# A change to a kernel

A Trainium2 kernel in raw Bass. Each change is traced through the code before it is run; then its result is given, and at the end why.

## The inputs

From the reference program:

~~~python
kernel_name = 'mk_prb_d1_jaxref_r8_12c2d6'
~~~

The reference program's inputs, by name, type and shape:

~~~text
L0_attn_hidden_states: float32 [4, 512, 512]
L0_attn_Wq: float32 [4096, 512]
L0_attn_Wk: float32 [1024, 512]
L0_attn_Wv: float32 [1024, 512]
L0_attn_Wo: float32 [512, 4096]
L0_attn_Wg: float32 [4096, 512]
L0_attn_Win: float32 [32, 512]
L0_attn_dt_bias: float32 [32]
L0_attn_A_log_bias: float32 [32]
L0_attn_gnorm_w: float32 [128]
L0_ffn_router_w: float32 [512, 16]
L0_ffn_router_b: float32 [16]
L0_ffn_router_bias: float32 [16]
L0_ffn_ew1: float32 [16, 512, 128]
L0_ffn_eb1: float32 [16, 128]
L0_ffn_ew2: float32 [16, 512, 128]
L0_ffn_eb2: float32 [16, 128]
L0_ffn_ew3: float32 [16, 128, 512]
L0_ffn_eb3: float32 [16, 512]
L0_ffn_sw1: float32 [512, 256]
L0_ffn_sb1: float32 [256]
L0_ffn_sw2: float32 [512, 256]
L0_ffn_sb2: float32 [256]
L0_ffn_sw3: float32 [256, 512]
L0_ffn_sb3: float32 [512]
~~~

## The kernel

This version passes the check below. Parts that the changes do not touch are left out, as marked.

~~~python
from contextlib import ExitStack
import numpy as np
import concourse.bass as bass
from concourse import mybir
F32 = mybir.dt.float32
F32R = mybir.dt.float32r
I32 = mybir.dt.int32
ALU = mybir.AluOpType
ACT = mybir.ActivationFunctionType
AX = mybir.AxisListType
P = 128
HID = 512
KC = HID // P
H, KV, D = 32, 8, 128
HG = H // KV
B, L = 4, 512
NCH = L // P
HALVES = 2
ROWS = B // HALVES
NT = ROWS * NCH
NTA = HALVES * NT
TOK = NT * P
E, GROUPS = 16, 4
# ... lines 24 to 27 left out
LN_EPS = 1e-5
# ... lines 29 to 35 stand in the diff
XQ = 6
CONSTS = 15
CONST_DMAS = 10
RT = E + E * E + MT
def build(nc, x, order, wq, wg, wkv, wo, wlog, dtb, alog, gnw, rb, rbias, ws1, wm, brow, b1, b2, rtab, cos, sin,
          gdram, xnd, xts, coefd, rld, bdram, slotmap, part, osd, out):
    ctx = ExitStack()
    with ctx:
        place = {}
        def sb(name, shape, dt=F32):
# ... lines 46 to 48 left out
        def as_f32(name):
            offset, shape = place[name]
            return nc.alloc_sbuf_tensor_at(name + "_f32", shape, F32, offset=offset)
        def pb(name):
            return ctx.enter_context(nc.psum_tensor(name, [P, 512], F32))
        gate = sb("gate", [P, HG, 512])
        yb = sb("yb", [P, NCH, 512])
# ... lines 56 to 61 left out
        coef = sb("coef", [P, 4, NT, H])
# ... lines 63 to 74 left out
        wgh = sb("wgh", [P, KC, 512], F32R)
        wgl = sb("wgl", [P, KC, 512], F32R)
        woh = sb("woh", [P, HG, 512], F32R)
        wol = sb("wol", [P, HG, 512], F32R)
        wkvh = sb("wkvh", [P, KC, 256], F32R)
        wkvl = sb("wkvl", [P, KC, 256], F32R)
        stage = sb("stage", [P, 2, 512])
        qh = sb("qh", [P, HG, 512], F32R)
        ql = sb("ql", [P, HG, 512], F32R)
        kh = sb("kh", [P, 512], F32R)
        kl = sb("kl", [P, 512], F32R)
        knh = sb("knh", [P, 3, P], F32R)
        knl = sb("knl", [P, 3, P], F32R)
        vh = sb("vh", [P, 512], F32R)
# ... lines 89 to 91 left out
        t2 = sb("t2", [P, 2, 512])
        y2 = sb("y2", [P, 512])
        rs = sb("rs", [P, NCH, 512])
        zh = sb("zh", [P, 512], F32R)
        zl = sb("zl", [P, 512], F32R)
        gbc = sb("gbc", [P, 2, 512])
        gm = sb("gm", [P, 2, 512])
        wfh = sb("wfh", [P, 512], F32R)
        wfl = sb("wfl", [P, 512], F32R)
        st = sb("st", [P, 512])
        sth = sb("sth", [P, 512], F32R)
        stl = sb("stl", [P, 512], F32R)
        vwh = sb("vwh", [P, 512], F32R)
        vwl = sb("vwl", [P, 512], F32R)
        cosb = sb("cosb", [P, 512])
        sinb = sb("sinb", [P, 512])
        ones = sb("ones", [P, P])
        ident = sb("ident", [P, P])
        upper = sb("upper", [P, P])
# ... lines 111 to 113 left out
        dtbb = sb("dtbb", [P, H])
        nA = sb("nA", [P, H])
        rbb = sb("rbb", [P, E])
# ... lines 117 to 120 left out
        rstd = sb("rstd", [P, NTA])
        lneps = sb("lneps", [P, 1])
        rmseps = sb("rmseps", [P, 1])
        one = sb("one", [P, 1])
        def flat(t):
# ... lines 126 to 140 stand in the diff
        shift = zhf[:, 192:192 + NTA]
# ... lines 142 to 154 stand in the diff
            return gate[:, t - NT, :] if t < NT + 4 else yb[:, t - NT - 4, :]
        def xt_group(g):
            if g < NT // 4:
                ts = slice(g * L, (g + 1) * L)
# ... lines 159 to 192 left out
        HH = [kh[:], vh[:], zh[:], wfh[:]]
        HL = [kl[:], vl[:], zl[:], wfl[:]]
        FW = [(wqfh, wqfl), (wgfh, wgfl)]
# ... lines 196 to 216 left out
        PJ = [pb("PJ0"), pb("PJ1")]
        SC, TR, YI, YE, CS, OU = [pb(n) for n in ("SC", "TR", "YI", "YE", "CS", "OU")]
        LG = [SC, YI]
        TB = [PJ[0], PJ[1], OU, YE]
# ... lines 221 to 224 left out
        DN = [[OU, YE, YI, SC], [YI, SC, YI, SC]]
        MX, MU, MH, MO = [PJ[0], PJ[1]], [TR, CS], SC, [OU, YE]
        def sem(name):
            return ctx.enter_context(nc.semaphore(name))
        per_step = dict(
            proj=10, tr=2, score=4, cstate=3, yinter=3, yintra=4, ssq=4, oproj=4,
            vraw=1, ropehi=5, vhi=1, knhi=1, dec=4, expg=3, vwhi=3, whi=4, sthi=3, tanh=4, ysq=4, ssqc=4,
            rsln=1, rms=1, zhi=4,
            coef=1, roperd=5, rope=5, q3lo=1, knlo=1, wsc=4, wlo=4, vwlo=3, stt=3, stlo=3, yt=3, y=4, gated=4, u=4, z=4, accd=4,
            ropelo=4, vlo=1, gmask=4, zlo=4,
        )
        LAGGED = {"oproj", "rsln", "rms", "zhi", "z", "accd", "zlo"}
        S = {k: sem("s_" + k) for k in per_step}
        const_in = sem("const_in")
# ... lines 239 to 248 left out
        wsplit_lo = sem("wsplit_lo")
        gb_in = [sem("gb_in0"), sem("gb_in1")]
        g_out = sem("g_out")
        dseq = sem("dve_chain")
        aseq = sem("act_chain")
# ... lines 254 to 256 left out
        xt_made = sem("xt_made")
# ... lines 258 to 264 stand in the diff
        lt_copied = sem("lt_copied")
        wl_hi = sem("wl_hi")
        wl_lo = sem("wl_lo")
        logits = sem("logits")
        to_act = sem("to_act")
        to_dve = sem("to_dve")
        g_made = sem("g_made")
        cums = sem("cums")
        gcum_made = sem("gcum_made")
        gtr = sem("gtr")
# ... lines 275 to 281 stand in the diff
        rtb_in = sem("rtb_in")
# ... lines 283 to 299 left out
        u_hi = sem("u_hi")
# ... lines 301 to 307 stand in the diff
        m3_hi = sem("m3_hi")
        m3_lo = sem("m3_lo")
# ... lines 310 to 319 left out
        m_dn = sem("m_dn")
# ... lines 321 to 347 left out
        def hold(eng, semaphore, count):
            eng.wait_ge(semaphore, count)
            eng.sem_inc(passed, 1)
        def wkvflat(t, j):
            return t[:, 2 * j:2 * j + 2, :].rearrange("p a b -> p (a b)")
# ... lines 353 to 356 left out
        def z_lo(pool, at, c, hi=zh, lo=zl):
            at.wait("zhi", c + 1)
            nc.gpsimd.tensor_tensor(lo[:], yb[:, c, :], hi[:].bitcast(F32), ALU.subtract).then_inc(S["zlo"], 1)
# ... lines 360 to 371 stand in the diff
            xv = x.rearrange("h t p n -> p (h t) n")
# ... lines 373 to 385 left out
            for t in range(NTA + 1):
                if t > NT:
                    hold(sp, xt_lo, t)
                    for k in range(2):
                        w = ((qh, ql), (woh, wol))[(t - 1 - NT) // 4][k]
                        sp.dma_start(xts[k, :, t - 1 - NT, :], plain(w[:, (t - 1) % 4, :])).then_inc(
# ... lines 392 to 417 stand in the diff
                    at = At(sp, s, half)
# ... lines 419 to 431 left out
                    def att_piece(j, src):
                        piece(half, (6 + kv * 14 + j, j % 2), src)
                    def row(w, k, j):
                        return w[bass.ds(k, 1), j].rearrange("o p n -> (o p) n")
                    if b == 0:
# ... lines 437 to 454 stand in the diff
                        att_piece(4, row(wo, kv, 0))
                        att_piece(5, row(wo, kv, 1))
# ... lines 457 to 557 left out
        def _(pool):
            g = nc.gpsimd
            made = [0]
            def link(ins):
                made[0] += 1
                ins.then_inc(const_made, 1)
                pool.wait_ge(const_made, made[0])
# ... lines 565 to 592 left out
            def step(half, kv, b, first=False):
# ... lines 594 to 597 left out
                    def gmasked(c):
                        pool.wait_ge(gb_in[c % 2], (s * 2 + c // 2 + 1) * 16)
                        if c < 2:
                            at.before("wlo", c + 3)
                        else:
                            at.wait("wlo", c - 1)
                        g.tensor_tensor(gm[:, c % 2, :].rearrange("p (h i) -> p h i", h=HG),
                                        gbc[:, c % 2, :].rearrange("p (h i) -> p h i", h=HG),
                                        amask[:].unsqueeze(1).broadcast_to([P, HG, P]),
                                        ALU.add).then_inc(S["gmask"], 1)
                    def rope_lo(i, hi, lo):
                        at.wait("ropehi", i + 1)
                        g.tensor_tensor(lo, t2[:, (5 * b + i) % 2, :], hi.bitcast(F32),
                                        ALU.subtract).then_inc(S["ropelo"], 1)
                    def v_lo():
                        at.wait("vhi", 1)
                        g.tensor_tensor(vl[:], vf[:], vh[:].bitcast(F32), ALU.subtract).then_inc(S["vlo"], 1)
                    def weight_lo(i):
                        if b == 0:
                            w_lo(i, wgh[:, i, :], wgl[:, i, :])
# ... lines 618 to 633 stand in the diff
                        weight_lo(1)
                        gmasked(0)
                        rope_lo(0, kh[:], kl[:])
# ... lines 637 to 722 left out
        def _(act):
            a = nc.scalar
            def split_hi(half, n, hi_out):
                act.wait_ge(stg[n[1]], ((piece_base(half) + n[0] - n[1]) // 2 + 1) * 16)
                a.activation(hi_out, stage[:, n[1], 0:hi_out.shape[-1]], ACT.Copy).then_inc(wsplit_hi, 1)
            for dst, src in ((cosb[:], cos), (sinb[:], sin), (dtbb[:], dtb.partition_broadcast(P)),
                             (nA[:], alog.partition_broadcast(P)), (rbb[:], rb.partition_broadcast(P)),
                             (rbiasb[:], rbias.partition_broadcast(P)), (gn[:], gnw), (b1t[:], b1), (b2t[:], b2),
# ... lines 731 to 736 stand in the diff
                    ln_std, 1)
# ... lines 738 to 747 stand in the diff
                a.activation(xt_parts(t)[0], TB[t % 4][:].rearrange("p (k n) -> p k n", k=KC),
                             ACT.Copy).then_inc(xt_hi, 1)
# ... lines 750 to 787 stand in the diff
                at.wait("rsln", 1)
                a.activation(rs[:], rs[:], ACT.Exp, scale=-0.5).then_inc(S["rms"], 1)
            def z_hi(at, c, hi=zh):
# ... lines 791 to 796 left out
            def step(half, kv, b, first=False):
# ... lines 798 to 803 left out
                        def rope_hi(i, hi):
                            at.wait("rope", i + 1)
                            a.activation(hi, t2[:, (5 * b + i) % 2, :], ACT.Copy).then_inc(S["ropehi"], 1)
                        def decay(c):
                            at.wait("gmask", c + 1)
                            for h in range(HG):
                                gv = gm[:, c % 2, h * P:(h + 1) * P]
                                ins = a.activation(gv, gv, ACT.Exp, bias=head(0, c, h))
                            ins.then_inc(S["dec"], 1)
# ... lines 813 to 824 left out
                        def weight_hi(i):
                            if b == 0:
                                w_hi(i, wgh[:, i, :])
                            else:
                                w_hi(4 + i, woh[:, i, :])
# ... lines 830 to 834 left out
                        def v_hi():
                            at.wait("tr", 1)
                            a.activation(vf[:], TR[:], ACT.Copy)
                            a.activation(vh[:], TR[:], ACT.Copy).then_inc(S["vhi"], 1)
                        def kn_hi():
                            at.wait("tr", 2)
# ... lines 841 to 885 stand in the diff
                            if not first:
# ... lines 887 to 899 left out
                        for c in range(NCH):
# ... lines 901 to 904 left out
                            if c < 3:
# ... lines 906 to 913 left out
                                a.activation(sth[:], st[:], ACT.Copy).then_inc(S["sthi"], 1)
                                if b == 1:
# ... lines 916 to 921 stand in the diff
                                if c == 1 and first and half == 0:
                                    act.wait_ge(cf_out, 32)
                                a.activation(rs[:, c - 1, :], TR[:], ACT.Copy).then_inc(S["ssqc"], 1)
# ... lines 925 to 961 left out
            a.activation(sm, sm, ACT.Exp).then_inc(rexp, 1)
            h_hi(0, 1)
# ... lines 964 to 970 stand in the diff
# ... lines 971 to 974 left out
            def w12_hi(k):
# ... lines 976 to 980 left out
# ... lines 981 to 987 stand in the diff
                a.activation(mxh[k % 2], MX[k % 2][:].rearrange("p (k n) -> p k n", k=KC), ACT.Copy).then_inc(mx_hi, 1)
            def evict(i):
                act.wait_ge(m_dn, i + 1 + 4)
# ... lines 991 to 1034 left out
        def _(pe):
            def mm3(out_, a_hi, a_lo, b_hi, b_lo, first, last):
# ... lines 1037 to 1049 stand in the diff
                pe.wait_ge(xt_lo, 4 * g + 4)
# ... lines 1051 to 1056 left out
            def turn_logits(g):
                pe.wait_ge(lt_copied, g + 1)
                for i in range(4):
                    o = (g % 2 * 4 + i) * LW
                    ins = nc.tensor.transpose(LG[g // 2][:, o:o + LW], lturned[g][:, i * P:(i + 1) * P],
                                              ident[0:LW, 0:LW])
                if g % 2:
                    ins.then_inc(logits, 1)
# ... lines 1065 to 1067 left out
            for g in range(4):
                for t in (4 * g + 4, 4 * g + 5):
# ... lines 1070 to 1089 stand in the diff
                    at.wait("zlo", c + 1)
# ... lines 1091 to 1099 left out
            def step(half, kv, b, first=False):
# ... lines 1101 to 1163 left out
                        if first and half == 0:
                            turn_logits(3)
                        at.before("gated", 4)
# ... lines 1167 to 1172 stand in the diff
                        at.before("ssqc", 4)
# ... lines 1174 to 1179 stand in the diff
                        for i in range(3):
                            ins = nc.tensor.transpose(TR[:, i * P:(i + 1) * P], t2[:, (5 * b) % 2, i * P:(i + 1) * P],
                                                      ident[:])
                        ins.then_inc(S["tr"], 1)
# ... lines 1184 to 1195 stand in the diff
                            out_proj(at, 0)
                        if b == 0:
# ... lines 1198 to 1203 stand in the diff
                        for c in range(NCH):
# ... lines 1205 to 1253 left out
            def first_ups(half):
# ... lines 1255 to 1258 left out
                pe.wait_ge(wsplit_lo, shared_base(half) + 4 + 2)
                at.before("ssqc", 4)
                at.before("stt", 3)
# ... lines 1262 to 1276 stand in the diff
            flush(0)
# ... lines 1278 to 1348 left out
        def _(dve):
# ... lines 1350 to 1352 left out
            def link(ins):
                n[0] += 1
                ins.then_inc(dseq, 1)
                dve.wait_ge(dseq, n[0])
            def bc(ap, shape, axis):
                return ap.unsqueeze(axis).broadcast_to(shape)
# ... lines 1359 to 1361 left out
            def aggregate(r):
                ts = LN_GROUPS[r]
# ... lines 1364 to 1369 stand in the diff
                    ln_rstd, 1)
            def low_parts(t):
                dve.wait_ge(xt_hi, t + 1)
# ... lines 1373 to 1384 stand in the diff
                low_parts(t)
# ... lines 1386 to 1443 stand in the diff
                v.scalar_tensor_tensor(yb[:, c, :], yb[:, c, :], gn[:, 0:1], rs[:, c, :], ALU.mult,
                                       ALU.mult).then_inc(S["z"], 1)
# ... lines 1446 to 1449 left out
            def step(half, kv, b, first=False):
# ... lines 1451 to 1491 left out
                        def head_coefs():
                            v.tensor_copy(hcoef[:, b],
                                          coef[:, :, b * NCH:(b + 1) * NCH, bass.ds(kv * HG, HG)]).then_inc(S["coef"], 1)
                            at.wait("coef", 1)
                        def v_rows():
                            at.wait("proj", 2)
                            at.before("ssq", 4)
                            v.tensor_copy(y2[:], PJ[1][:]).then_inc(S["vraw"], 1)
                        def gated(c):
                            at.wait("tanh", c + 1)
# ... lines 1502 to 1526 stand in the diff
                            rope(2, 1)
# ... lines 1528 to 1542 left out
                        for c in range(NCH):
# ... lines 1544 to 1546 left out
                            v.tensor_tensor(wfl[:], gm[:, c % 2, :], wfh[:].bitcast(F32),
                                            ALU.subtract).then_inc(S["wlo"], 1)
                            if c < 3:
                                if half == 1 and c == 0 and b == 1:
# ... lines 1551 to 1558 stand in the diff
                                at.wait("cstate", c + 1)
                                if c == 0:
                                    v.tensor_copy(st[:], CS[:]).then_inc(S["stt"], 1)
# ... lines 1562 to 1684 left out
            def route_ranks():
                link(v.tensor_tensor(prod, m12, over_picks(pos), ALU.mult))
                summed(rr, prod)
# ... lines 1688 to 1823 left out
        wg=by_group(att["Wg"], HG * D),
# ... lines 1825 to 1841 left out
    def scratch(name, shape, dt=F32):
        return nc.dram_tensor(name, shape, dt, kind="Internal").ap()
# ... lines 1844 to 1856 left out
~~~

## The check

Each version is built for the chip and then run in the instruction-level simulator with its race detector on. The run must end, and the outputs must be finite and agree with the reference within bounds. A version can fail by a data race, a semaphore race, a deadlock, NaN or inf, wrong values, a read of memory that it has not written, or a refusal by the build. The simulator fills memory that was never written with NaN and refuses most reads of bytes that still belong to an earlier tile.

## Change 1, to the kernel above

~~~diff
--- before.py
+++ after.py
@@ -29,7 +29,7 @@
 MASKED = -1e30
 LW = H + E
 STEPS = KV * ROWS
-LN_GROUPS = [slice(0, 2), slice(2, 4), slice(4, 8), slice(8, 16)]
+LN_GROUPS = [slice(0, 2), slice(2, 4), slice(4, 6), slice(6, 8), slice(8, 12), slice(12, 16)]
 HALF_PIECES = 6 + 14 * KV + 4
 SECOND_BASE = 120
 PW = 3 * 512 // 4
@@ -126,15 +126,16 @@
             return t[:].rearrange("p a b -> p (a b)")
         def plain(t):
             return t.bitcast(F32)
-        zhf, zlf, qhf, wghf, wglf, wohf, wolf, wfhf, wflf, vwhf, vwlf = [
-            as_f32(name) for name in ("zh", "zl", "qh", "wgh", "wgl", "woh", "wol", "wfh", "wfl", "vwh", "vwl")]
+        zhf, zlf, qhf, wghf, wglf, wohf, wolf, wfhf, wflf, vwhf, vwlf, khf, klf, sthf, stlf = [
+            as_f32(name) for name in ("zh", "zl", "qh", "wgh", "wgl", "woh", "wol", "wfh", "wfl", "vwh", "vwl", "kh",
+                                      "kl", "sth", "stl")]
         gflat, rflat, gmflat = flat(gate), flat(rs), flat(gm)
         wgfh, wgfl, wqfh, wqfl = flat(wgh), flat(wgl), flat(wqh), flat(wql)
-        xring = [t2[:, 0, :], t2[:, 1, :], gbc[:, 0, :], gbc[:, 1, :]]
+        xring = [t2[:, 0, :], t2[:, 1, :], gbc[:, 0, :], gbc[:, 1, :], st[:], y2[:]]
         wlh = wgfh[:, 0:KC * LW].rearrange("p (k n) -> p k n", k=KC)
         wll = wgfl[:, 0:KC * LW].rearrange("p (k n) -> p k n", k=KC)
         wlraw = rflat[:, 0:KC * LW].rearrange("p (k n) -> p k n", k=KC)
-        brraw = gmflat[0:E + 1, 0:768]
+        brraw = nc.alloc_sbuf_tensor_at("brraw", [P, 1024], F32, offset=place["vh"][0])[0:E + 1, 0:768]
         brh, brl = wgfh[0:E + 1, 1024:1792], wgfl[0:E + 1, 1024:1792]
         bst = zhf[:, 0:6 * NTA].rearrange("p (t n) -> p t n", t=NTA)
         mv = zhf[:, 128:128 + 2 * NTA].rearrange("p (t n) -> p t n", t=NTA)
@@ -142,13 +143,19 @@
         lturned = [t[0:LW, :] for t in (wfhf, wflf, vwhf, vwlf)]
         def tokens_heads(t):
             return t.rearrange("p (t n) -> p t n", t=NTA)
-        zz, ee, uu, ll = [tokens_heads(gate[:, j, :]) for j in range(4)]
-        dd, gg = [tokens_heads(yb[:, j, :]) for j in range(2)]
-        gcum = yb[:, 2, :]
+        def tokens_half(t):
+            return t.rearrange("p (t n) -> p t n", t=NT)
+        def two(t):
+            return tokens_half(t[:, 0:NT * H]), tokens_half(t[:, NT * H:2 * NT * H])
+        places = ((sthf[:], stlf[:], khf[:]), (gate[:, 0, :], gate[:, 1, :], yb[:, 0, :]))
+        zz, ee = zip(*[two(p[0]) for p in places])
+        uu, ll = zip(*[two(p[1]) for p in places])
+        dd, gg = zip(*[two(p[2]) for p in places])
+        gcum = (klf[:, 0:NT * H], yb[:, 1, 0:NT * H])
         rlog = zlf[:, 0:NTA * E].rearrange("p (t n) -> p t n", t=NTA)
-        cf = [tokens_heads(rs[:, k, :]) for k in range(4)]
         cfall = rs[:].rearrange("p k (t n) -> p k t n", t=NTA)
-        gT = gmflat[:, 0:512].rearrange("p (a b) -> p a b", a=4)
+        cf = [[tokens_half(rs[:, k, r * NT * H:(r + 1) * NT * H]) for k in range(4)] for r in range(HALVES)]
+        gT = [w.rearrange("p (a b) -> p a b", a=2) for w in (gmflat[:, 0:256], yb[:, 2, 0:256])]
         def xtile(t):
             if t < NT:
                 return acc[:, t, :]
@@ -258,7 +265,9 @@
         xt_tr = sem("xt_tr")
         xt_hi = sem("xt_hi")
         xt_lo = sem("xt_lo")
-        xn_out = [sem(f"xn_out{j}") for j in range(4)]
+        m3_in, m3_from = [sem("m3_in0"), sem("m3_in1")], 32
+        xn_out = [sem(f"xn_out{j}") for j in range(4)] + m3_in
+        xn_all = [16 * 3] * 4 + [16 * 2] * 2
         mb_in, mb_from = [sem(f"mb_in{j}") for j in range(4)], 32
         xts_out = [sem(f"xts_out{j}") for j in range(4)] + mb_in
         lt_made = sem("lt_made")
@@ -275,7 +284,7 @@
         gt_copied = sem("gt_copied")
         rl_made = sem("rl_made")
         cf_made = sem("cf_made")
-        cf_copied = sem("cf_copied")
+        wq_free = sem("wq_free")
         cf_out = sem("cf_out")
         b3_in = sem("b3_in")
         rt_in = sem("rt_in")
@@ -301,7 +310,6 @@
         u_lo = sem("u_lo")
         u_down = sem("u_down")
         u_add = sem("u_add")
-        m3_in = [sem("m3_in0"), sem("m3_in1")]
         mx_in = [sem(f"mx_in{j}") for j in range(4)]
         m12_hi = sem("m12_hi")
         m12_lo = sem("m12_lo")
@@ -360,12 +368,6 @@
         block = ctx.enter_context(nc.Block())
         @block.sync
         def _(sp):
-            for name, n in per_step.items():
-                sp.sem_inc(S[name], n)
-            sp.sem_inc(wsplit_lo, 2)
-            sp.sem_inc(m12_lo, 2)
-            sp.sem_inc(m3_lo, 2)
-            sp.sem_inc(m_dn, 4)
             def piece(half, n, src):
                 hold(sp, wsplit_lo, piece_base(half) + n[0] + 1)
                 sp.dma_start(stage[:, n[1], 0:src.shape[-1]], src).then_inc(stg[n[1]], 16)
@@ -392,26 +394,22 @@
                             xts_out[t - 1 - NT], 16)
                 if t < NTA:
                     hold(sp, xt_made, t + 1)
-                    sp.dma_start(xnd[t], xring[t % 4]).then_inc(xn_out[t % 4], 16)
-                if t in (4, 6, 8, 10):
-                    n = t // 2
+                    sp.dma_start(xnd[t], xring[t % 6]).then_inc(xn_out[t % 6], 16)
+                if t in (6, 7, 11, 12):
+                    n = {6: 2, 7: 3, 11: 4, 12: 5}[t]
                     piece(0, (n, n % 2), wq[0, n - 2])
             hold(sp, br_lo, 1)
             sp.dma_start(bdram[:, 0, :], plain(brh)).then_inc(br_out, 16)
             sp.dma_start(bdram[:, 1, :], plain(brl)).then_inc(br_out, 16)
-            def store_decays():
-                hold(sp, gt_copied, 1)
-                for a in range(HALVES):
-                    for j in range(4):
-                        sp.dma_start(gdram[a, :, j:NT:4, :], gT[j * H:(j + 1) * H, 2 * a:2 * a + 2, :]).then_inc(
-                            g_out, 16)
+            def store_decays(r):
+                hold(sp, gt_copied, r + 1)
+                for j in range(4):
+                    sp.dma_start(gdram[r, :, j:NT:4, :], gT[r][j * H:(j + 1) * H, :, :]).then_inc(g_out, 16)
+            def store_coefs():
                 hold(sp, rl_made, 1)
                 sp.dma_start(rld, rlog.rearrange("p t n -> p (t n)")).then_inc(cf_out, 16)
                 hold(sp, cf_made, 1)
                 sp.dma_start(coefd, cfall[:, :, NT:NTA, :]).then_inc(cf_out, 16)
-                hold(sp, g_out, 16 * NT)
-                for j in range(4):
-                    hold(sp, xn_out[j], 16 * 4)
             def step(half, kv, b, first=False):
                     kvn = (kv + 1) % KV
                     s = half * STEPS + kv * ROWS + b
@@ -437,18 +435,21 @@
                         att_piece(0, row(wg, kv, 0))
                         att_piece(1, row(wg, kv, 1))
                         if first and half == 0:
-                            att_piece(2, row(wg, kv, 2))
-                            att_piece(3, row(wg, kv, 3))
-                            store_decays()
+                            store_decays(0)
+                            hold(sp, g_out, 16 * 4)
+                            for done, count in zip(xn_out, xn_all):
+                                hold(sp, done, count)
                         gload(0)
                         gload(1)
                         if first and half == 1:
                             hold(sp, u_add, 8)
                             sp.dma_start(part.rearrange("t p n -> p t n"), acc[:]).then_inc(part_out, 16)
-                        if not (first and half == 0):
-                            att_piece(2, row(wg, kv, 2))
-                            att_piece(3, row(wg, kv, 3))
+                        att_piece(2, row(wg, kv, 2))
+                        att_piece(3, row(wg, kv, 3))
                         gload(2)
+                        if first and half == 0:
+                            store_coefs()
+                            store_decays(1)
                         if first and half == 1:
                             hold(sp, part_out, 16)
                             sp.dma_start(acc[:], xv[:, NT:NTA, :]).then_inc(x1_in, 16)
@@ -618,16 +619,18 @@
                         else:
                             w_lo(4 + i, woh[:, i, :], wol[:, i, :])
                     if first and half == 0:
+                        pool.wait_ge(to_act, 3)
+                        pool.wait_ge(gtr, 1)
                         rope_lo(0, kh[:], kl[:])
                         v_lo()
+                        rope_lo(1, qh[:, 0, :], ql[:, 0, :])
                         weight_lo(0)
                         weight_lo(1)
-                        rope_lo(1, qh[:, 0, :], ql[:, 0, :])
+                        rope_lo(2, qh[:, 1, :], ql[:, 1, :])
+                        gmasked(0)
+                        rope_lo(3, qh[:, 2, :], ql[:, 2, :])
                         weight_lo(2)
                         weight_lo(3)
-                        rope_lo(2, qh[:, 1, :], ql[:, 1, :])
-                        rope_lo(3, qh[:, 2, :], ql[:, 2, :])
-                        gmasked(0)
                         gmasked(1)
                     else:
                         weight_lo(0)
@@ -731,6 +734,7 @@
                              (orderb[:], order.partition_broadcast(P))):
                 act.dma_start(dst, src).then_inc(const_in, 16)
             act.wait_ge(const_made, CONSTS)
+            a.activation(klf[:, 511:512], one[:, 0:1], ACT.Sqrt)
             def deviation(r):
                 act.wait_ge(ln_stats, r + 1)
                 a.activation(rstd[:, LN_GROUPS[r]], mv[:, LN_GROUPS[r], 1], ACT.Sqrt, bias=lneps[:, 0:1]).then_inc(
@@ -738,10 +742,10 @@
             def normalise(t):
                 r = [i for i, ts in enumerate(LN_GROUPS) if ts.start <= t < ts.stop][0]
                 act.wait_ge(ln_rstd, r + 1)
-                if t >= 4:
-                    act.wait_ge(xn_out[t % 4], 16 * (t // 4))
-                    act.wait_ge(xt_tr, t - 3)
-                a.activation(xring[t % 4], xtile(t), ACT.Identity, scale=rstd[:, t:t + 1],
+                if t >= 6:
+                    act.wait_ge(xn_out[t % 6], 16 * (t // 6))
+                    act.wait_ge(xt_tr, t - 5)
+                a.activation(xring[t % 6], xtile(t), ACT.Identity, scale=rstd[:, t:t + 1],
                              bias=shift[:, t:t + 1]).then_inc(xt_made, 1)
             def high_parts(t):
                 act.wait_ge(xt_tr, t + 1)
@@ -750,38 +754,52 @@
             def copy_turned(g):
                 act.wait_ge(lt_made, g + 1)
                 a.activation(lturned[g], LTB[g % 2][0:LW, :], ACT.Copy).then_inc(lt_copied, 1)
+            def decays_exp(r):
+                act.wait_ge(to_act, 3 * r + 1)
+                a.activation(ee[r], ee[r], ACT.Exp, scale=-1.0).then_inc(to_dve, 1)
+            def decays_log(r):
+                act.wait_ge(to_act, 3 * r + 2)
+                a.activation(ll[r], uu[r], ACT.Ln).then_inc(to_dve, 1)
+            def decays_ends(r):
+                act.wait_ge(to_act, 3 * r + 3)
+                for k in (2, 3):
+                    a.activation(cf[r][k], cf[r][k], ACT.Exp).then_inc(to_dve, 1)
+            def decays_turned(r):
+                act.wait_ge(gtr, r + 1)
+                a.activation(gT[r], LG[r][:, 0:256].rearrange("p (a b) -> p a b", a=2), ACT.Copy).then_inc(
+                    gt_copied, 1)
             deviation(0)
             act.wait_ge(wl_in, 16)
             a.activation(wlh, wlraw, ACT.Copy).then_inc(wl_hi, 1)
             a.activation(onesr[:], ones[:], ACT.Copy)
             normalise(0)
             normalise(1)
-            deviation(1)
             for t in range(NTA):
-                if t == 2:
-                    deviation(2)
-                elif t == 6:
-                    deviation(3)
+                if t in (0, 1, 2, 4, 6):
+                    deviation((1, 2, 3, 3, 4, 4, 5)[t])
                 if t + 2 < NTA:
                     normalise(t + 2)
                 high_parts(t)
-                if t in (1, 2):
-                    split_hi(0, (t - 1, t - 1), wkvflat(wkvh, t - 1))
-                elif t in (4, 6, 8, 10):
-                    n = t // 2
+                if t in (3, 4):
+                    split_hi(0, (t - 3, t - 3), wkvflat(wkvh, t - 3))
+                elif t in (9, 10, 14, 15):
+                    n = {9: 2, 10: 3, 14: 4, 15: 5}[t]
                     split_hi(0, (n, n % 2), wqh[:, n - 2, :])
-                if t in (7, 11, 15):
+                if t in (5, 9, 13):
                     copy_turned(t // 4 - 1)
-                if t == 12:
+                if t == 6:
                     act.wait_ge(br_in, 16)
                     a.activation(brh, brraw, ACT.Copy).then_inc(br_hi, 1)
-                elif t == 5:
+                elif t == 7:
                     act.wait_ge(const_in, 16 * CONST_DMAS)
                     a.activation(gn[:], gn[:], ACT.Copy, scale=0.5).then_inc(aseq, 1)
                     a.activation(b1t[:], b1t[:], ACT.Copy, scale=0.5).then_inc(aseq, 1)
-            a.activation(nA[:], nA[:], ACT.Exp).then_inc(aseq, 1)
+                elif t == 12:
+                    decays_exp(0)
+                    a.activation(nA[:], nA[:], ACT.Exp).then_inc(aseq, 1)
             act.wait_ge(aseq, 3)
             copy_turned(3)
+            decays_log(0)
             def rms_batch(at, half):
                 at.before("ssqc", 4)
                 a.activation(rs[:], rs[:], ACT.Ln, scale=1.0 / D, bias=rmseps[:, 0:1]).then_inc(S["rsln"], 1)
@@ -841,45 +859,46 @@
                             a.activation(knh[:], TR[:, 0:3 * P].rearrange("p (a b) -> p a b", a=3),
                                          ACT.Copy).then_inc(S["knhi"], 1)
                         if first and half == 0:
-                            act.wait_ge(to_act, 1)
-                            a.activation(ee, ee, ACT.Exp, scale=-1.0).then_inc(to_dve, 1)
+                            act.wait_ge(cums, 1)
                             rope_hi(0, kh[:])
-                            act.wait_ge(to_act, 2)
-                            a.activation(ll, uu, ACT.Ln).then_inc(to_dve, 1)
+                            decays_ends(0)
                             v_hi()
+                            decays_turned(0)
+                            for done in xts_out:
+                                act.wait_ge(done, 32)
+                            rope_hi(1, qh[:, 0, :])
+                            decays_exp(1)
                             act.wait_ge(br_out, 48)
                             weight_hi(0)
                             weight_hi(1)
-                            for done in xts_out:
-                                act.wait_ge(done, 32)
-                            rope_hi(1, qh[:, 0, :])
-                            weight_hi(2)
                             kn_hi()
-                            weight_hi(3)
                             rope_hi(2, qh[:, 1, :])
-                            act.wait_ge(to_act, 3)
-                            a.activation(cf[2], cf[2], ACT.Exp).then_inc(to_dve, 1)
-                            a.activation(cf[3], cf[3], ACT.Exp).then_inc(to_dve, 1)
+                            decays_log(1)
                             rope_hi(3, qh[:, 2, :])
-                            act.wait_ge(gtr, 1)
-                            a.activation(gT, YE[:].rearrange("p (a b) -> p a b", a=4), ACT.Copy).then_inc(
-                                gt_copied, 1)
-                            rope_hi(4, qh[:, 3, :])
                             at.wait("coef", 1)
                             vw_hi(0)
+                            decay(0)
+                            weight_hi(2)
+                            weight_hi(3)
+                            rope_hi(4, qh[:, 3, :])
+                            decays_ends(1)
+                            decays_turned(1)
                             silu_gate(0)
-                            decay(0)
                         else:
                             if b == 0:
                                 at.before("proj", 10)
                             else:
                                 at.before("oproj", 4)
                             if half == 1 and b == 1 and type(kv) is int:
+                                rms_batch(at, half)
                                 act.wait_ge(slots_made, 1)
-                            weight_hi(0)
-                            weight_hi(1)
-                            if not first:
-                                rms_batch(at, half)
+                                weight_hi(0)
+                                weight_hi(1)
+                            else:
+                                weight_hi(0)
+                                weight_hi(1)
+                                if not first:
+                                    rms_batch(at, half)
                             rope_hi(0, kh[:])
                             v_hi()
                             rope_hi(1, qh[:, 0, :])
@@ -916,6 +935,8 @@
                                     for j in (2 * c, 2 * c + 1):
                                         w_hi(8 + j, wkvflat(wkvh, j) if j < 2 else wqh[:, j - 2, :])
                                 silu_gate(c + 1)
+                                if c == 1 and first and half == 0:
+                                    act.wait_ge(g_out, 16 * 8)
                                 exp_g(c + 1)
                             if c:
                                 at.wait("ssq", c)
@@ -964,7 +985,7 @@
             for f in (2, 3):
                 h_act(0, f)
                 h_hi(0, f)
-            act.wait_ge(u_down, NT)
+            act.wait_ge(wq_free, 1)
             for j in range(4):
                 split_hi(1, (2 + j, j % 2), wqh[:, j, :])
             attention(1)
@@ -981,7 +1002,7 @@
                 act.wait_ge(m12_lo, k + 1)
                 a.activation(w12h[k % 2], raw, ACT.Copy).then_inc(m12_hi, 1)
             def w3_hi(k):
-                act.wait_ge(m3_in[k % 2], 16 * (k // 2 + 1))
+                act.wait_ge(m3_in[k % 2], m3_from + 16 * (k // 2 + 1))
                 a.activation(w3h[k % 2], raw3[k % 2], ACT.Copy).then_inc(m3_hi, 1)
             def x_hi(k):
                 act.wait_ge(mx_tr, k + 1)
@@ -1037,13 +1058,19 @@
                 nc.tensor.matmul(out_, a_hi, b_hi, start=first, stop=False)
                 nc.tensor.matmul(out_, a_hi, b_lo, start=False, stop=False)
                 return nc.tensor.matmul(out_, a_lo, b_hi, start=False, stop=last)
+            for name, n in per_step.items():
+                pe.sem_inc(S[name], n)
+            pe.sem_inc(wsplit_lo, 2)
+            pe.sem_inc(m12_lo, 2)
+            pe.sem_inc(m3_lo, 2)
+            pe.sem_inc(m_dn, 4)
             pe.wait_ge(const_made, CONSTS)
             def turn_rows(t):
                 pe.wait_ge(xt_made, t + 1)
                 if t >= 4:
                     pe.wait_ge(xt_lo, t - 3)
                 for k in range(KC):
-                    ins = nc.tensor.transpose(TB[t % 4][:, k * P:(k + 1) * P], xring[t % 4][:, k * P:(k + 1) * P],
+                    ins = nc.tensor.transpose(TB[t % 4][:, k * P:(k + 1) * P], xring[t % 6][:, k * P:(k + 1) * P],
                                               ident[:])
                 ins.then_inc(xt_tr, 1)
             def turned_logits(g):
@@ -1070,20 +1097,20 @@
                     if t < NTA:
                         turn_rows(t)
                 turned_logits(g)
-                if g:
-                    turn_logits(g - 1)
                 for t in (4 * g + 6, 4 * g + 7):
                     if t < NTA:
                         turn_rows(t)
-            def sum_decays():
-                pe.wait_ge(g_made, 1)
-                nc.tensor.matmul(OU[:], upper[:], gg.rearrange("p t n -> p (t n)"), start=True, stop=True)
-                nc.tensor.matmul(CS[:], ones[:], gg.rearrange("p t n -> p (t n)"), start=True, stop=True).then_inc(
-                    cums, 1)
-            def turn_decays():
-                pe.wait_ge(gcum_made, 1)
-                for i in range(4):
-                    ins = nc.tensor.transpose(YE[:, i * P:(i + 1) * P], gcum[:, i * P:(i + 1) * P], ident[:])
+                if g < 3:
+                    turn_logits(g)
+            def sum_decays(r):
+                pe.wait_ge(g_made, r + 1)
+                values = gg[r].rearrange("p t n -> p (t n)")
+                nc.tensor.matmul(LG[r][:, 0:256], upper[:], values, start=True, stop=True)
+                nc.tensor.matmul(LG[r][:, 256:512], ones[:], values, start=True, stop=True).then_inc(cums, 1)
+            def turn_decays(r):
+                pe.wait_ge(gcum_made, r + 1)
+                for i in range(2):
+                    ins = nc.tensor.transpose(LG[r][:, i * P:(i + 1) * P], gcum[r][:, i * P:(i + 1) * P], ident[:])
                 ins.then_inc(gtr, 1)
             def out_proj(at, c, heads=range(HG), hi=zh, lo=zl, bank=OU):
                 if heads[0] == 0:
@@ -1167,6 +1194,8 @@
                         project(1, [wkvh[:, k, P:2 * P] for k in range(KC)], [wkvl[:, k, P:2 * P] for k in range(KC)])
                         if b == 0:
                             weights(0)
+                        if first and half == 0:
+                            sum_decays(0)
                         at.wait("roperd", 1)
                         proj_q(0)
                         at.wait("vraw", 1)
@@ -1174,6 +1203,8 @@
                         for i in range(4):
                             ins = nc.tensor.transpose(TR[:, i * P:(i + 1) * P], y2[:, i * P:(i + 1) * P], ident[:])
                         ins.then_inc(S["tr"], 1)
+                        if first and half == 0:
+                            turn_decays(0)
                         proj_q(1)
                         at.wait("rope", 1)
                         at.wait("vhi", 1)
@@ -1184,12 +1215,10 @@
                         for j in (2, 3):
                             at.wait("roperd", j)
                             proj_q(j)
-                            if j == 2 and first and half == 0:
-                                sum_decays()
                         if b == 1:
                             weights(8)
                         if first and half == 0:
-                            turn_decays()
+                            sum_decays(1)
                         if half == 1 and type(kv) is int:
                             pe.wait_ge(u_add, NT)
                         if not first:
@@ -1198,6 +1227,8 @@
                             weights(4)
                         at.wait("roperd", 4)
                         proj_g(0)
+                        if first and half == 0:
+                            turn_decays(1)
                         at.wait("ropelo", 4)
                         at.wait("q3lo", 1)
                         scores(0)
@@ -1262,15 +1293,21 @@
                 shared_up(half, 1)
             def shared_down(half, blk, tiles=range(NCH)):
                 pe.wait_ge(u_lo, u_count(half, 2 * blk + 1))
+                def product(t, j):
+                    ts = slice(t * P, (t + 1) * P)
+                    return mm3(DN[half][t][:], HH[2 * blk + j][:, ts], HL[2 * blk + j][:, ts],
+                               FW[j][0][:, 1024:1536], FW[j][1][:, 1024:1536], j == 0, False)
+                if half == 0 and blk == 1:
+                    for t in range(NCH):
+                        pe.wait_ge(u_add, t + 1)
+                        ins = product(t, 0)
+                    ins.then_inc(wq_free, 1)
                 for t in tiles:
-                    if half == 0 and blk:
-                        pe.wait_ge(u_add, t + 1)
-                    elif half == 1 and blk * NCH + t >= 2:
+                    if half == 1 and blk * NCH + t >= 2:
                         pe.wait_ge(u_add, NT + blk * NCH + t - 1)
-                    ts = slice(t * P, (t + 1) * P)
-                    for j in range(2):
-                        mm3(DN[half][t][:], HH[2 * blk + j][:, ts], HL[2 * blk + j][:, ts], FW[j][0][:, 1024:1536],
-                            FW[j][1][:, 1024:1536], j == 0, False)
+                    if half or blk == 0:
+                        product(t, 0)
+                    product(t, 1)
                     nc.tensor.matmul(DN[half][t][:], onesr[0:2, :], b3s, start=False, stop=True).then_inc(u_down, 1)
             attention(0)
             first_ups(0)
@@ -1364,6 +1401,8 @@
                 for t in range(ts.start, ts.stop):
                     ins = v.bn_aggr(mv[:, t, :], bst[:, t, :])
                 ins.then_inc(ln_stats, 1)
+            def scales(r):
+                ts = LN_GROUPS[r]
                 dve.wait_ge(ln_std, r + 1)
                 link(v.reciprocal(rstd[:, ts], rstd[:, ts]))
                 v.scalar_tensor_tensor(shift[:, ts], mv[:, ts, 0], -1.0, rstd[:, ts], ALU.mult, ALU.mult).then_inc(
@@ -1373,12 +1412,56 @@
                 hi, lo = xt_parts(t)
                 v.tensor_tensor(lo, TB[t % 4][:].rearrange("p (k n) -> p k n", k=KC), plain(hi),
                                 ALU.subtract).then_inc(xt_lo, 1)
+            shape = [P, NT, H]
+            def decays_a(r):
+                dve.wait_ge(logits, r + 1)
+                lg = LG[r][:, 0:NT * LW].rearrange("p (t n) -> p t n", t=NT)
+                link(v.tensor_tensor(zz[r], lg[:, :, 0:H], bc(dtbb[:], shape, 1), ALU.add))
+                link(v.tensor_scalar(dd[r], zz[r], -1.0, None, ALU.mult))
+                v.tensor_tensor(ee[r], zz[r], dd[r], ALU.max).then_inc(to_act, 1)
+                ins = v.tensor_tensor(rlog[:, r * NT:(r + 1) * NT, :], lg[:, :, H:LW], bc(rbb[:], [P, NT, E], 1),
+                                      ALU.add)
+                if r:
+                    ins.then_inc(rl_made, 1)
+            def decays_b(r):
+                dve.wait_ge(to_dve, 4 * r + 1)
+                link(v.tensor_scalar(uu[r], ee[r], 1.0, None, ALU.add))
+                v.tensor_scalar(dd[r], uu[r], 1.0, None, ALU.subtract).then_inc(to_act, 1)
+            def decays_c(r):
+                dve.wait_ge(to_act, 3 * r + 2)
+                link(v.tensor_scalar(gg[r], dd[r], 0.0, None, ALU.is_equal))
+                link(v.tensor_tensor(dd[r], dd[r], gg[r], ALU.add))
+                link(v.reciprocal(dd[r], dd[r]))
+                link(v.tensor_tensor(dd[r], dd[r], ee[r], ALU.mult))
+                dve.wait_ge(to_dve, 4 * r + 2)
+                link(v.tensor_tensor(ll[r], ll[r], gg[r], ALU.add))
+                link(v.tensor_tensor(ll[r], ll[r], dd[r], ALU.mult))
+                link(v.scalar_tensor_tensor(cf[r][1], zz[r], 0.0, ll[r], ALU.max, ALU.add))
+                link(v.tensor_scalar(gg[r], cf[r][1], -1.0, None, ALU.mult))
+                v.tensor_tensor(gg[r], gg[r], bc(nA[:], shape, 1), ALU.mult).then_inc(g_made, 1)
+            def decays_d(r):
+                dve.wait_ge(cums, r + 1)
+                link(v.tensor_copy(gcum[r], LG[r][:, 0:256]))
+                gc3 = tokens_half(gcum[r])
+                last3 = tokens_half(LG[r][:, 256:512])
+                v.tensor_scalar(cf[r][0], gc3, -1.0, None, ALU.mult).then_inc(gcum_made, 1)
+                v.tensor_tensor(cf[r][2], last3, gc3, ALU.subtract)
+                v.tensor_copy(cf[r][3], last3).then_inc(to_act, 1)
+            def decays_e(r):
+                dve.wait_ge(to_dve, 4 * r + 4)
+                link(v.tensor_tensor(cf[r][2], cf[r][2], cf[r][1], ALU.mult))
+                if r:
+                    dve.sem_inc(cf_made, 1)
+                else:
+                    link(v.tensor_copy(coef[:], cfall[:, :, 0:NT, :]))
             stats(0)
             link(stats(1))
             aggregate(0)
+            scales(0)
             stats(2)
             link(stats(3))
             aggregate(1)
+            scales(1)
             dve.wait_ge(wl_hi, 1)
             v.tensor_tensor(wll, wlraw, plain(wlh), ALU.subtract).then_inc(wl_lo, 1)
             for t in range(NTA):
@@ -1386,58 +1469,21 @@
                 if t < 6:
                     stats(2 * t + 4)
                     ins = stats(2 * t + 5)
-                    if t in (1, 5):
+                    if t in (0, 1, 3, 5):
                         link(ins)
-                        aggregate(t // 4 + 2)
-                elif t == 13:
+                        aggregate((2, 3, 4, 4, 5, 5)[t])
+                if t in (1, 2, 4, 6):
+                    scales((1, 2, 3, 3, 4, 4, 5)[t])
+                if t == 8:
                     dve.wait_ge(br_hi, 1)
                     v.tensor_tensor(brl, brraw, plain(brh), ALU.subtract).then_inc(br_lo, 1)
-            dve.wait_ge(const_in, 16 * CONST_DMAS)
-            shape = [P, NT, H]
-            def decays_a():
-                for r in range(HALVES):
-                    dve.wait_ge(logits, r + 1)
-                    lg = LG[r][:, 0:NT * LW].rearrange("p (t n) -> p t n", t=NT)
-                    ins = v.tensor_tensor(zz[:, r * NT:(r + 1) * NT, :], lg[:, :, 0:H], bc(dtbb[:], shape, 1), ALU.add)
-                link(ins)
-                link(v.tensor_scalar(dd, zz, -1.0, None, ALU.mult))
-                v.tensor_tensor(ee, zz, dd, ALU.max).then_inc(to_act, 1)
-            def router_logits():
-                for r in range(HALVES):
-                    lg = LG[r][:, 0:NT * LW].rearrange("p (t n) -> p t n", t=NT)
-                    ins = v.tensor_tensor(rlog[:, r * NT:(r + 1) * NT, :], lg[:, :, H:LW], bc(rbb[:], [P, NT, E], 1),
-                                          ALU.add)
-                ins.then_inc(rl_made, 1)
-            def decays_b():
-                dve.wait_ge(to_dve, 1)
-                link(v.tensor_scalar(uu, ee, 1.0, None, ALU.add))
-                v.tensor_scalar(dd, uu, 1.0, None, ALU.subtract).then_inc(to_act, 1)
-            def decays_c():
-                dve.wait_ge(to_act, 2)
-                link(v.tensor_scalar(gg, dd, 0.0, None, ALU.is_equal))
-                link(v.tensor_tensor(dd, dd, gg, ALU.add))
-                dve.wait_ge(to_dve, 2)
-                v.tensor_tensor(ll, ll, gg, ALU.add)
-                link(v.reciprocal(dd, dd))
-                link(v.tensor_tensor(ll, ll, ee, ALU.mult))
-                link(v.tensor_tensor(ll, ll, dd, ALU.mult))
-                link(v.scalar_tensor_tensor(cf[1], zz, 0.0, ll, ALU.max, ALU.add))
-                link(v.tensor_scalar(gg, cf[1], -1.0, None, ALU.mult))
-                v.tensor_tensor(gg, gg, bc(nA[:], [P, NTA, H], 1), ALU.mult).then_inc(g_made, 1)
-            def decays_d():
-                dve.wait_ge(cums, 1)
-                link(v.tensor_copy(gcum, OU[:]))
-                gc3 = tokens_heads(gcum)
-                last3 = tokens_heads(CS[:])
-                v.tensor_scalar(cf[0], gc3, -1.0, None, ALU.mult).then_inc(gcum_made, 1)
-                v.tensor_tensor(cf[2], last3, gc3, ALU.subtract)
-                v.tensor_copy(cf[3], last3).then_inc(to_act, 1)
-            def decays_e():
-                dve.wait_ge(to_dve, 4)
-                link(v.tensor_tensor(cf[2], cf[2], cf[1], ALU.mult))
-                dve.sem_inc(cf_made, 1)
-                v.tensor_copy(coef[:], cfall[:, :, 0:NT, :]).then_inc(cf_copied, 1)
-                dve.wait_ge(cf_copied, 1)
+                elif t == 10:
+                    dve.wait_ge(const_in, 16 * CONST_DMAS)
+                    decays_a(0)
+                elif t == 13:
+                    decays_b(0)
+            dve.wait_ge(aseq, 3)
+            decays_c(0)
             def late_z(at, c):
                 at.wait("rms", 1)
                 at.before("u", c + 1)
@@ -1502,25 +1548,27 @@
                             v.scalar_tensor_tensor(gate[:, c, :], gate[:, c, :], 1.0, PJ[c % 2][:], ALU.add,
                                                    ALU.mult).then_inc(S["gated"], 1)
                         if first and half == 0:
-                            dve.wait_ge(xn_out[0], 64)
-                            dve.wait_ge(xn_out[1], 64)
+                            for done, count in zip(xn_out, xn_all):
+                                dve.wait_ge(done, count)
                             rope(0, 0)
-                            decays_a()
+                            decays_d(0)
                             v_rows()
-                            decays_b()
                             rope(1, 0)
-                            decays_c()
+                            decays_e(0)
+                            head_coefs()
+                            decays_a(1)
                             rope(2, 1)
-                            decays_d()
+                            decays_b(1)
                             rope(3, 0)
-                            decays_e()
-                            head_coefs()
+                            decays_c(1)
                             rope(4, 1)
-                            router_logits()
+                            decays_d(1)
                         else:
                             head_coefs()
                             rope(0, 0)
                             v_rows()
+                            if first:
+                                route_ranks()
                             rope(1, 0)
                             if not first:
                                 late_z(at, 0)
@@ -1551,8 +1599,10 @@
                                     dve.wait_ge(x1_in, 16)
                                 if not first:
                                     late_acc(at, c, 1 - b)
-                                elif half == 1:
-                                    (route_ranks, route_bases, route_gates)[c]()
+                                elif half == 0 and c == 0:
+                                    decays_e(1)
+                                elif half == 1 and c < 2:
+                                    (route_bases, route_gates)[c]()
                                 if c < 2:
                                     vw_lo(c + 1)
                             if c < 3:
~~~

### Trace

1. Hunks in order.
- `LN_GROUPS`: 4 to 6 groups; `ln_stats`, `ln_std`, `ln_rstd` reach 6.
- `xring` gains `st`, `y2`; `brraw` moves over `vh`/`vl`.
- `zz, ee, uu, ll, dd, gg, gcum, cf, gT` are split per half; half 0 of all but `cf` and `gT` sits in `sthf, stlf, khf, klf`.
- `xn_out` grows to 6, borrowing `m3_in` (`m3_from` 32); `wq_free` replaces `cf_copied`.
- The initial `sem_inc`s move from SP to PE.
- SP: ring `% 6`, pieces at 6, 7, 11, 12; `store_decays(r)`, `store_coefs`.
- Pool: waits on `to_act`, `gtr`; new order.
- ACT: a warm-up Sqrt into `klf[:, 511]`, decay helpers, a new prologue and first step, waits on `g_out` 128, `wq_free`, `m3_from`.
- PE: `sum_decays(r)` and `turn_decays(r)` use `LG[r]` (SC, YI); `shared_down` is split.
- DVE: `scales` split off, `decays_*` per half, `route_ranks` earlier.

2. Moved increments. They open PE's stream, and `S[...]`, `wsplit_lo`, `m12_lo`, `m3_lo` and `m_dn` get their real increments only behind PE work. SP's first `hold(sp, wsplit_lo, ...)` now waits for PE, which issues these before any wait, so no cycle forms.

3. Ring counts. For t = 0..15, slots 0..3 get three stores (48) and slots 4, 5 get two (32). This matches `xn_all` and `m3_from`. `normalise(15)` waits `xn_out[3] >= 32` (stores 3 and 9) and `xt_tr >= 10` (row 9 turned). The third store to that slot depends on `normalise(15)`, so no other increment can meet the wait.

4. LN groups. ACT calls `deviation` 0, then 1, 2, 3, 4, 5 at t = 0, 1, 2, 4, 6. DVE calls `aggregate` 2, 3, 4, 5 at t = 0, 1, 3, 5 and `scales` 2, 3, 4, 5 at t = 1, 2, 4, 6.
- `normalise(4)` (ACT t=2) needs `scales(2)`, at DVE t=1 behind `low_parts(1)`, which needs `high_parts(1)` at ACT t=1, already issued.
- `normalise(6)` (t=4) needs DVE t=2.
- `normalise(8)` (t=6) needs DVE t=4.
- `normalise(12)` (t=10) needs DVE t=6.
- `deviation(5)` (t=6) needs DVE t=5, which needs `high_parts(5)`.

Each wait has an earlier producer.

5. Prologue cycle? PE issues rows 4, 5, `turned_logits(0)`, rows 6, 7, `turn_logits(0)`. `copy_turned(0)` at ACT t=5 needs `xt_lo >= 4` and rows up to 5, all available; row 6 is made at t=4 and row 7 at t=5, ahead of it. For g=1, `copy_turned(1)` at t=9 lets `turn_logits(1)` raise `logits` to 1, after rows 10 and 11 (made at t=8, 9). `decays_a(0)` at DVE t=10 then runs, `decays_exp(0)` at ACT t=12 follows, then `decays_b(0)` at DVE t=13, `decays_log(0)`, and `decays_c(0)` behind `aseq >= 3`. SP's piece 2 at t=6 needs piece 0 split (ACT t=3); piece 4 at t=11 needs ACT t=9, whose rows do not depend on SP past t=5. The chain runs forward only.

6. Aliases in `khf`, `klf`. `dd[0]`, `gg[0]` fill `khf`; `gcum[0]` is `klf[:, 0:256]`, apart from column 511.
- `rope_hi(0, kh)` waits `cums >= 1`, so both matmuls have read `gg[0]`; `dd[0]` was last read before `g_made`.
- `rope_lo(0)` writes `kl` after `to_act >= 3` (DVE reads of `gcum[0]`) and `gtr >= 1` (PE reads).
- The warm-up write precedes ACT's `ropehi` increment, which Pool waits on.
- `zz/ee/uu/ll[0]` are linked done before `sth`/`stl` are written much later.

7. `brraw` over `vh`/`vl`. Its last reader is DVE t=8. `v_hi` waits `tr`, behind `vraw` from DVE, which comes later. `brraw` is `[17, 768]` fp32 inside 4096 bytes; the lines between `vh` and `t2` are left out. `gT[0]` in `gm[:, 0, 0:256]` is read by the store; `gmasked(0)` waits `gb_in`, issued after `hold(sp, g_out, 64)`. That closes the overwrite.

8. Bank SC (`LG[0]`). Is `sum_decays(0)` clear of the logits reads? `rlog` for r=0 carries no increment, but it precedes `decays_b(0)`'s linked instruction on DVE's strict FIFO queue (the Trainium skill, "PSUM — Partial Sum Buffer"), and `g_made` comes later still. Is `turn_decays(0)` clear? It waits only `gcum_made >= 1`, raised by `v.tensor_scalar(cf[r][0], gc3, ...)`. The next two instructions, `v.tensor_tensor(cf[r][2], last3, gc3, ...)` and `v.tensor_copy(cf[r][3], last3)`, read `LG[r][:, 256:512]`, in the same bank that the transposes write at `[:, 0:256]`. Before the change the transposes went to YE while DVE read CS, so the sharing is new. The same page states that disjoint columns of one bank still collide, so another ordering is needed.

9. Ordering for r=0 on PE. The printed lines before `turn_decays(0)` include `at.wait("vraw", 1)`. On DVE the order is `decays_d(0)`, then `v_rows()`, whose copy raises `vraw` on completion, after the `last3` reads. PE against DVE is closed.

10. ACT against DVE on SC. `decays_turned(0)` reads SC after `gtr`, and after `decays_ends(0)` waited `to_act >= 3`, raised by the last `last3` read. Closed. `scores(0)` follows `at.wait("q3lo", 1)` and `ropelo` 4, which sit behind ACT `ropehi` increments issued after `decays_turned(0)`.

11. Bank YI, r=1. DVE order: `rope(4, 1)`, then `decays_d(1)`. PE order: `sum_decays(1)`, `weights(4)`, `at.wait("roperd", 4)`, `proj_g(0)`, `turn_decays(1)`.
- `roperd` 4 comes from `rope(3, 0)`, before `decays_d(1)`.
- `weights(4)` waits on Pool's weight splits, which follow ACT's `weight_hi(2)` and `weight_hi(3)`. Both precede `decays_ends(1)` on ACT, so they carry no knowledge of `to_act` 6.
- The only wait tied to `decays_d(1)` is `pe.wait_ge(gcum_made, 2)`.

That increment fires when `cf[1][0]` is written. DVE then reads `YI[:, 256:512]` twice while PE is free to write `YI[:, 0:256]`. The bodies of `proj_g` and `weights` are left out, but they precede the `gcum_made` wait, and the printed DVE order offers no later increment that PE consumes first. The bytes are disjoint, while the bank and all four quadrants are shared. PE is idle at that wait, so the overlap is likely in time as well as unordered.

12. Remaining places.
- Deadlock in the first step: `gcum_made` 2 needs `rope(4, 1)`, which needs `ropelo` of i=2 and `proj_q(3)`, both earlier; `decay(0)` needs `gload(0)`, behind `gt_copied` 1. No cycle.
- `gT[1]` in `yb[:, 2, 0:256]` is read by the store, guarded by `act.wait_ge(g_out, 16 * 8)` before `exp_g(2)`. The writer of `yb[:, 2]` is left out.
- `g_out`: 64 is held on SP before the second four stores issue, so 64 and 128 are unambiguous.
- `shared_down` half 0, blk 1: the banks `[OU, YE, YI, SC]` are distinct, so four open groups keep their bits; `wq_free` follows the last read of `FW[0]`.
- Operands: `cf[r][2]` takes one PSUM input; Pool touches no PSUM; new space is aliased.

13. Weighing. The counts, aliases and waits in steps 2 to 10 and 12 close on printed lines. Step 11 leaves PE's transposes into YI unordered against DVE's reads of `last3` in the same bank, in the first step of half 0. No fault is found earlier. The forecast is a PSUM bank conflict, counted as a data race; a pass remains possible if the detector compares bytes only.

Verdict before the run: it fails with a data race (chance of passing: 40 in 100).

### Result

The version failed with a data race.

~~~text
PsumBankConflict: PSUM bank conflict (core 0): PE WRITE(YI) and the earlier DVE READ(YI) both use PSUM bank 4, partitions 0-31, and nothing orders them: the earlier instruction is DVE instruction #124 and engine PE is only synchronized with DVE instructions through #122.
Prior Instruction I-10286 : DVE TensorCopy out=[dt.float32@rs_set+1792:[[2048, 128], [1, 256]]] in=[dt.float32@YI_set+256:[[512, 128], [1, 256]]]  update:S[to_act]++1
Current Instruction I-5567 :  PE Matmult wait:S[gcum_made]>=2 out=[dt.float32@YI_set:[[512, 128], [1, 128]]] in=[dt.float32@ident_set:[[128, 128], [1, 128]], dt.float32@yb_set+512:[[2048, 128], [1, 128]]] start_tensor_calc=True stop_tensor_calc=True is_transpose=True tile_size=(128, 128) tile_position=(0, 0) 
~~~

## Trying a fix

Step 11 found this fault: PE's transpose into YI waits `gcum_made` >= 2, which covers DVE through #122, while TensorCopy #124 still reads `YI_set+256` in bank 4. The repair must raise `gcum_made` behind both `last3` reads; moving its instruction last serves both halves.

~~~diff
--- before.py
+++ after.py
@@ -1445,7 +1445,7 @@
                 gc3 = tokens_half(gcum[r])
                 last3 = tokens_half(LG[r][:, 256:512])
-                v.tensor_scalar(cf[r][0], gc3, -1.0, None, ALU.mult).then_inc(gcum_made, 1)
                 v.tensor_tensor(cf[r][2], last3, gc3, ALU.subtract)
                 v.tensor_copy(cf[r][3], last3).then_inc(to_act, 1)
+                v.tensor_scalar(cf[r][0], gc3, -1.0, None, ALU.mult).then_inc(gcum_made, 1)
             def decays_e(r):
                 dve.wait_ge(to_dve, 4 * r + 4)
~~~

`gcum_made` now follows every DVE read of `LG[r]`, and no count or wait changes. The new risk is that `to_act` no longer covers the `gc3` read or the `cf[r][0]` write. Pool's `gtr` wait and ACT's in `decays_turned` cover that read, and the `link` in `decays_e` covers the write. A second fault in the left-out parts of the large change could still have been hidden, so a pass is likely but not certain. Chance of passing: 77 in 100.

The patched version passed the check.

The pass confirms that nothing the check tests is left unordered at YI; the patched version was not run on a chip. The patch cures the fault: PE's existing `gcum_made` wait now covers both `last3` reads in each half. It gives up only the chance for `turn_decays` to overlap those two reads, and keeps the rest of the change. The sentence before the patch that the repair must raise `gcum_made` behind both reads is too strong: keeping the old order and having PE also wait for `to_act` >= 3 * r + 3 before the transposes would order the same accesses. That form was not run.

## Why change 1 failed

The deciding rule comes from the Trainium skill, "PSUM — Partial Sum Buffer": two engines must be kept apart per bank and quadrant, even on disjoint columns. Before the change the same increment order was harmless, because the transposes wrote YE while `last3` was read from CS. A chip would be harmed when the two overlap: the page reports error status 1004 and wrong data for colliding reads.

The trace in hindsight. Step 11 decided it, after step 8 found the new sharing of one bank, and step 9 holds for r = 0. One claim in step 13 is false: steps 2 to 10 and 12 do not all close on printed lines, since steps 7 and 12 themselves note lines that are left out. The message settles the closing doubt: the detector compares banks, not only bytes. It also settles the doubt over the unseen `proj_g` and `weights`, which gave PE no later DVE knowledge. Step 7 (layout of `vh`, `vl`), step 11 (the meaning of `weights(4)`) and step 12 (writer of `yb[:, 2]`) rested on left-out lines; the patched version keeps those lines, and the check accepts them.

To carry over. When a change brings two of PE, VectorE and ScalarE to the same PSUM bank and quadrant, check that their accesses are ordered, whatever the columns. The increment that the later engine waits on must sit on or after the earlier engine's last access before that point, or another wait must give the same order. Check each unrolled instance separately, since an incidental wait may cover one and not the other.
